# A change to a kernel

A Trainium2 kernel in Tile. Each change is traced through the code before it is run; then its result is given, and at the end why.

## The inputs

The reference program's inputs, by name, type and shape:

~~~text
L0_attn_x: float32 [32, 256, 128]
L0_attn_Wkqv: float32 [16, 128, 264]
L0_attn_bkqv: float32 [16, 264]
L0_attn_Wp: float32 [128, 128]
L0_attn_bp: float32 [128]
L0_ffn_gate_w: float32 [16, 128]
L0_ffn_e_bias: float32 [16]
L0_ffn_gate_proj: float32 [16, 64, 128]
L0_ffn_up_proj: float32 [16, 64, 128]
L0_ffn_down_proj: float32 [16, 128, 64]
L0_ffn_shared_gate_w: float32 [64, 128]
L0_ffn_shared_up_w: float32 [64, 128]
L0_ffn_shared_down_w: float32 [128, 64]
L1_attn_wq: float32 [128, 128]
L1_attn_wk: float32 [128, 128]
L1_attn_wv: float32 [128, 128]
L1_attn_wo: float32 [128, 128]
L1_ffn_w1: float32 [128, 512]
L1_ffn_b1: float32 [512]
L1_ffn_w2: float32 [512, 128]
L1_ffn_b2: float32 [128]
~~~

## The kernel

This version passes the check below. Parts that the changes do not touch are left out, as marked.

~~~python
import math
from contextlib import ExitStack
import concourse.bass as bass
import concourse.tile as tile
from concourse import mybir
from concourse._compat import with_exitstack
from concourse.masks import make_identity
F32 = mybir.dt.float32
BF16 = mybir.dt.bfloat16
AF = mybir.ActivationFunctionType
ALU = mybir.AluOpType
AX = mybir.AxisListType
PSUM = bass.MemoryType.PSUM
P = 128
B, N, D = 32, 256, 128
T = B * N
TG = 4
GT = TG * P
NG = T // GT
QUAD = 4
EPS = 1e-5
H = 16
DH = D // H
ROWS = 32
HG = P // ROWS
NHG = H // HG
# ... lines 27 to 32 left out
class Net:
    def __init__(self, ctx, tc, w, out):
        self.tc, self.nc, self.w, self.out = tc, tc.nc, w, out
        nc = self.nc
        self.const = const = ctx.enter_context(tc.tile_pool(name="const", bufs=1))
        self.ident = const.tile([P, P], F32, name="ident")
        make_identity(nc, self.ident)
        self.eps = const.tile([P, 1], F32, name="eps")
        nc.gpsimd.memset(self.eps, EPS)
        self.xg = []
        x = w["x"]
        for g in range(NG):
            t = const.tile([P, TG, D], F32, name=f"x{g}")
            eng = nc.sync if g % 2 == 0 else nc.gpsimd
            eng.dma_start(out=t, in_=x[g * GT : (g + 1) * GT, :].rearrange("(t p) d -> p t d", p=P))
            self.xg.append(t)
# ... lines 49 to 58 left out
    def stats(self, pool, quad):
        nc = self.nc
        n = QUAD * TG
        mv = pool.tile([P, n, 2], F32, tag="mv", name=f"mv{quad}")
        for i in range(n):
            st = pool.tile([P, nc.vector.BN_STATS_DIM], F32, tag="st", bufs=4, name=f"st{quad}_{i}")
            nc.vector.bn_stats(st, self.xg[quad * QUAD + i // TG][:, i % TG, :])
            nc.vector.bn_aggr(mv[:, i, :], st)
        rstd = pool.tile([P, n], F32, tag="rstd", name=f"rstd{quad}")
        nc.scalar.activation(rstd, mv[:, :, 1], AF.Sqrt, bias=self.eps)
        nc.vector.reciprocal(rstd, rstd)
        return mv, rstd
    def normed(self, pool, psum, tag, g, mv, rstd, bufs=2):
        nc = self.nc
        xn = pool.tile([P, TG, D], F32, tag="xn", bufs=2, name=f"xn{g}")
        for t in range(TG):
            i = (g % QUAD) * TG + t
            nc.vector.tensor_scalar(
                xn[:, t, :], self.xg[g][:, t, :], mv[:, i, 0:1], rstd[:, i : i + 1], ALU.subtract, ALU.mult
            )
        ps = psum.tile([P, GT], F32, tag=tag, name=f"xnT_ps{g}")
        for t in range(TG):
            nc.tensor.transpose(ps[:, t * P : (t + 1) * P], xn[:, t, :], self.ident)
        xT = pool.tile([P, GT], F32, tag="xT", bufs=bufs, name=f"xT{g}")
        nc.scalar.copy(xT, ps)
        return xT
    def add_transposed(self, pool, psum, tag, g, yT):
        nc = self.nc
        ps = psum.tile([P, TG, D], F32, tag=tag, name=f"y_ps{g}")
        for t in range(TG):
            nc.tensor.transpose(ps[:, t, :], yT[:, t * P : (t + 1) * P], self.ident)
        nc.vector.tensor_add(self.xg[g], ps, self.xg[g])
    def value_tiles(self, pool, n):
        nc = self.nc
        tiles = []
        for i in range(2):
            va = pool.tile([P, n, H, ROWS], F32, name=f"va{i}")
            nc.gpsimd.memset(va, 0.0)
            nc.gpsimd.memset(va[:, :, :, DH : DH + 1], 1.0)
            tiles.append(va)
        return tiles
    def causal_attention(self, prep):
        nc, tc = self.nc, self.tc
        scale = 1.0 / math.sqrt(D)
        with (
            tc.tile_pool(name="a0w", bufs=1) as wp,
            tc.tile_pool(name="a0", bufs=2) as pool,
            tc.tile_pool(name="a0ps", bufs=2, space=PSUM) as psum,
        ):
            w_v = wp.tile([P, D], F32, name="w_v")
            m_all = wp.tile([P, H, D], F32, name="m_all")
            m_bias = wp.tile([P, H], F32, name="m_bias")
            c_w = wp.tile([P, H], F32, name="c_w")
# ... lines 112 to 115 left out
            mask = wp.tile([P, N], F32, name="mask")
            nc.gpsimd.memset(mask, 0.0)
            nc.gpsimd.affine_select(
                out=mask, in_=mask, pattern=[[-1, N]], compare_op=ALU.is_ge,
                fill=MASKED, base=P, channel_multiplier=1,
            )
            vas = self.value_tiles(wp, TG)
            w_p = self.load(wp, "wp")
            halves = []
            for i in range(2):
                half = [
                    pool.tile([P, HG, N], F32, tag=t, bufs=3, name=f"{n}{i}").rearrange("p h (l d) -> p (h l) d", l=2)
                    for t, n in (("p1", "wq"), ("pa", "wk"))
                ]
                for h in range(0, H // 2, HG):
                    for x, n, eng in zip(half, ("wq", "wk"), (nc.scalar, nc.sync)):
                        o = i * H // 2 + h
                        eng.dma_start(out=x[:, h : h + HG], in_=self.w[n][:, o : o + HG])
                halves.append(half)
            bk, bq = self.load(wp, "bk"), self.load(wp, "bq")
            nc.scalar.dma_start(out=w_v, in_=self.w["wv"])
            vecs = psum.tile([P, 3, H], F32, tag="pj", name="vecs")
            for h in range(0, H, HG):
                wq, wk = (x[:, h % (H // 2) : h % (H // 2) + HG] for x in halves[h // (H // 2)])
                ps = psum.tile([P, HG, D], F32, tag="s", bufs=3, name=f"m_ps{h}")
                for j in range(HG):
                    nc.tensor.matmul(ps[:, j], wq[:, j], wk[:, j], start=True, stop=True)
                nc.scalar.copy(m_all[:, h : h + HG], ps)
            for h in range(H):
                wq, wk = (x[:, h % (H // 2)] for x in halves[h // (H // 2)])
                nc.tensor.matmul(vecs[:, 0, h : h + 1], wk, bq[:, h : h + 1], start=True, stop=True)
                nc.tensor.matmul(vecs[:, 1, h : h + 1], wq, bk[:, h : h + 1], start=True, stop=True)
            bb = wp.tile([P, H], F32, name="bb")
            nc.vector.tensor_mul(bb, bq, bk)
            nc.tensor.matmul(vecs[:, 2], ones, bb, start=True, stop=True)
# ... lines 151 to 187 stand in the diff
                hs = slice(hg * HG, (hg + 1) * HG)
                lo = pool.tile([P, 2, HG], F32, tag="lo", bufs=3, name=f"lo_{name}")
                p0 = pool.tile([P, HG, P], F32, tag="p0", bufs=3, name=f"p0_{name}")
                p1 = pool.tile([P, HG, N], F32, tag="p1", bufs=3, name=f"p1_{name}")
                def masked(out, x, m, accum):
                    nc.vector.tensor_tensor_reduce(
                        out=out, in0=x, in1=m, scale=-scale, scalar=3e38, op0=ALU.add, op1=ALU.min, accum_out=accum
                    )
                s0 = psum.tile([P, HG, P], F32, tag="s", bufs=3, name=f"s0_{name}")
                for j in range(HG):
# ... lines 198 to 203 stand in the diff
                        nc.tensor.matmul(
                            s[:, l], tT[:, j + l, o + P : o + N], xT[:, o : o + N], start=True, stop=True
# ... lines 206 to 233 stand in the diff
                va = G["va"]
                for _, _, i, pa, pb in pair:
                    for k in range(2):
                        for j in range(HG):
                            nc.tensor.matmul(
                                av[j * ROWS : (j + 1) * ROWS, i, k * P :], va[:, 2 * i + k, hg * HG + j, :],
# ... lines 240 to 248 stand in the diff
                        nc.tensor.transpose(
                            o_ps[:, hg * HG : (hg + 1) * HG, :].rearrange("p h r -> p (h r)"),
                            oT[:, hg, (2 * i + k) * P : (2 * i + k + 1) * P],
                            self.ident,
                        )
# ... lines 254 to 306 stand in the diff
        self.gate_w, self.e_bias = self.load(keep, "gate_w", nc.gpsimd), self.load_row(keep, "e_bias")
        self.before = {}
        for m in (NE, ng):
            self.before[m] = keep.tile([P, m, m], F32, name=f"before{m}")
            nc.gpsimd.memset(self.before[m], 1.0)
            nc.gpsimd.affine_select(
                out=self.before[m], in_=self.before[m], pattern=[[1, m], [-1, m]], compare_op=ALU.is_gt,
                fill=0.0, base=0, channel_multiplier=0,
            )
        self.xt = [dram.tile([P, GT], F32, name=f"xt{g}") for g in range(NG)]
        self.rows = [dram.tile([NE, GT], F32, name=f"rows{g}") for g in range(NG)]
# ... lines 318 to 320 left out
    def preparation(self, quad, pool, psum, tag):
        nc = self.nc
        n = QUAD * TG
        ng = NE // NPG
        groups = range(quad * QUAD, (quad + 1) * QUAD)
        def tile_of(name, shape):
            return pool.tile(shape, F32, tag=name, name=f"{name}{quad}")
        mv, rstd = tile_of("rmv", [P, n, 2]), tile_of("rrstd", [P, n])
        s, c = tile_of("score", [P, n, NE]), tile_of("choice", [P, n, NE])
        wt = tile_of("wt", [P, n, NE])
        def statistics(g):
            for t in range(TG):
                st = pool.tile([P, nc.vector.BN_STATS_DIM], F32, tag="rst", bufs=2, name=f"rst{g}_{t}")
                nc.vector.bn_stats(st, self.xg[g][:, t, :])
                nc.vector.bn_aggr(mv[:, (g % QUAD) * TG + t, :], st)
# ... lines 336 to 354 stand in the diff
                    logits[:, t, :], xT[:, t * P : (t + 1) * P], self.gate_w, start=True, stop=True
                )
            part = slice((g % QUAD) * TG, (g % QUAD + 1) * TG)
            nc.scalar.activation(s[:, part], logits, AF.Tanh, scale=0.5)
        def compare(part, x, m, out, name):
            k = part.stop - part.start
            a = x[:, part].unsqueeze(3).to_broadcast([P, k, m, m])
            b = x[:, part].unsqueeze(2).to_broadcast([P, k, m, m])
            gt = pool.tile([P, k, m, m], F32, tag=f"gt{m}", name=f"gt{name}")
            nc.vector.tensor_tensor(gt, b, a, ALU.is_gt)
# ... lines 365 to 369 left out
        def best_groups():
            nc.vector.tensor_scalar(s, s, 0.5, 0.5, ALU.mult, ALU.add)
            nc.vector.tensor_add(c, s, self.e_bias.unsqueeze(1).to_broadcast([P, n, NE]))
            c4 = c.rearrange("p n (g e) -> p (n g) e", e=NPG)
            hi, lo = tile_of("rhi", [P, n * ng, 2]), tile_of("rlo", [P, n * ng, 2])
            nc.vector.tensor_tensor(hi, c4[:, :, 0:2], c4[:, :, 2:4], ALU.max)
            nc.vector.tensor_tensor(lo, c4[:, :, 0:2], c4[:, :, 2:4], ALU.min)
# ... lines 377 to 379 left out
            nc.vector.tensor_tensor(lom, lo[:, :, 0:1], lo[:, :, 1:2], ALU.max)
# ... lines 381 to 389 left out
        def weights(g):
            part = slice((g % QUAD) * TG, (g % QUAD + 1) * TG)
            rank = pool.tile([P, n, NE], F32, tag="rank", name=f"rank{g}")
            compare(part, c, NE, rank, f"e{g}")
            w = wt[:, part]
            nc.vector.scalar_tensor_tensor(w, rank[:, part], TOP_K - 0.5, s[:, part], ALU.is_lt, ALU.mult)
            tot = pool.tile([P, TG, 1], F32, tag="tot", name=f"tot{g}")
            nc.vector.tensor_reduce(tot, w, AX.X, ALU.add)
            nc.vector.tensor_scalar(tot, tot, 1e-20, None, ALU.add)
            nc.vector.reciprocal(tot, tot)
            nc.vector.scalar_tensor_tensor(w, w, SCALING, tot.to_broadcast([P, TG, NE]), ALU.mult, ALU.mult)
        def turned(g):
            ps = psum.tile([NE, GT], F32, tag=tag, name=f"wT_ps{g}")
            for t in range(TG):
                nc.tensor.transpose(ps[:, t * P : (t + 1) * P], wt[:, (g % QUAD) * TG + t, :], self.ident)
            wT = pool.tile([NE, GT], F32, tag="wT", name=f"wT{g}")
            nc.scalar.copy(wT, ps)
            nc.sync.dma_start(out=self.rows[g], in_=wT)
# ... lines 408 to 415 stand in the diff
        self.xc = [dram.tile([P, GT], F32, name=f"xc{g}") for g in range(NG)]
        self.rv = keep.tile([P, NG, TG], F32, name="rv")
        self.ra = keep.tile([P, NG, TG, 2, H], F32, name="ra")
        self.ends = keep.tile([P, 2, NG], F32, name="ends")
        self.flag = keep.tile([1, 1], mybir.dt.int32, name="flag")
    def survey(self, pool, psum, g):
        nc = self.nc
        mv = pool.tile([P, TG, 2], F32, tag="smv", name=f"smv{g}")
        xn = pool.tile([P, TG, D], F32, tag="sxn", bufs=1, name=f"sxn{g}")
        for t in range(TG):
            st = pool.tile([P, nc.vector.BN_STATS_DIM], F32, tag="sst", bufs=4, name=f"sst{g}_{t}")
            nc.vector.bn_stats(st, self.xg[g][:, t, :])
            nc.vector.bn_aggr(mv[:, t, :], st)
            nc.gpsimd.tensor_scalar(xn[:, t, :], self.xg[g][:, t, :], mv[:, t, 0:1], None, ALU.subtract)
        rv = self.rv[:, g]
        nc.vector.tensor_scalar(rv, mv[:, :, 1], EPS, None, ALU.add)
        nc.vector.reciprocal(rv, rv)
        ps = psum.tile([P, GT], F32, tag="w", name=f"xc_ps{g}")
        for t in range(TG):
            nc.tensor.transpose(ps[:, t * P : (t + 1) * P], xn[:, t, :], self.ident)
        xc = pool.tile([P, GT], F32, tag="sxc", name=f"sxc{g}")
        nc.scalar.copy(xc, ps)
        nc.sync.dma_start(out=self.xc[g], in_=xc)
        n2 = pool.tile([P, TG, 2 * H], F32, tag="sn2", name=f"sn2_{g}")
        for i in range(2):
            qk = psum.tile([P, 2, 2 * D], F32, tag="w", name=f"sqk{g}_{i}")
# ... lines 442 to 446 left out
            sq = pool.tile([P, 2, 2 * D], F32, tag="ssq", bufs=1, name=f"ssq{g}_{i}")
            nc.scalar.activation(sq, qk, AF.Square)
            nc.vector.tensor_reduce(
                n2[:, 2 * i : 2 * i + 2], sq.rearrange("p t (h d) -> p t h d", d=DH), AX.X, ALU.add
# ... lines 451 to 455 left out
        nc.vector.tensor_scalar(ra, n2, -1.0, 1.0, ALU.mult, ALU.add)
        nc.vector.reciprocal(ra, ra)
    def survey_result(self, pool, psum):
# ... lines 459 to 466 left out
        ps = psum.tile([1, P], F32, tag="w", name="flag_ps")
        nc.tensor.transpose(ps, least, self.ident)
        nc.vector.tensor_reduce(self.flag, ps, AX.X, ALU.min)
    def experts(self, prep):
        nc, tc = self.nc, self.tc
        NCH = NE * INTER // P
        w_g, w_u, w_d, s_g, s_u, s_d = (self.w_e[n] for n in ("w_g", "w_u", "w_d", "s_g", "s_u", "s_d"))
        with (
            tc.tile_pool(name="mo", bufs=2) as pool,
            tc.tile_pool(name="mops", bufs=2, space=PSUM) as psum,
        ):
            def fetched(g):
                xT = pool.tile([P, GT], F32, tag="xT", bufs=3, name=f"bxT{g}")
                nc.sync.dma_start(out=xT, in_=self.xt[g])
                wb = pool.tile([P, NCH, GT], F32, tag="wb", bufs=3, name=f"wb{g}")
                rows = self.rows[g].rearrange("(c e) t -> e c t", e=2)
                for c in range(0, NCH, 1 if g == 0 else NCH):
                    cs = slice(c, c + 1 if g == 0 else NCH)
                    for e in range(2):
                        nc.sync.dma_start(
                            out=wb[e * INTER : (e + 1) * INTER, cs], in_=rows[e, cs].partition_broadcast(INTER)
                        )
                return xT, wb
            pieces = self.preparation(NG // QUAD - 1, prep, psum, "w")
            ready = fetched(0)
            for g in range(NG):
                xT, wb = ready
                y_ps = psum.tile([P, GT], F32, tag="y", name=f"y_ps{g}")
                for c in range(NCH + 1):
                    if c == 1 and g + 1 < NG:
# ... lines 497 to 502 left out
                    g_ps = psum.tile([P, GT], F32, tag="g", name=f"g_ps{g}_{c}")
                    nc.tensor.matmul(g_ps[:m, :], wg, xT, start=True, stop=True)
                    u_ps = psum.tile([P, GT], F32, tag="u", name=f"u_ps{g}_{c}")
                    nc.tensor.matmul(u_ps[:m, :], wu, xT, start=True, stop=True)
                    act = pool.tile([P, GT], F32, tag="act", bufs=3, name=f"act{g}_{c}")
# ... lines 508 to 512 left out
                    if c % 2 == 1 and pieces:
                        pieces.pop(0)()
                yT = pool.tile([P, GT], F32, tag="yT", name=f"yT{g}")
                nc.scalar.copy(yT, y_ps)
# ... lines 517 to 519 left out
    def queue_after(self, ins, last):
        if last is not None:
            self.tc.add_manual_dep(
                ins.ins, last.ins.name,
# ... lines 524 to 527 left out
    def hyperbolic_attention(self):
# ... lines 529 to 533 left out
        with (
            tc.tile_pool(name="a1w", bufs=1) as wp,
            tc.tile_pool(name="a1", bufs=2) as pool,
            tc.tile_pool(name="a1ps", bufs=2, space=PSUM) as psum,
        ):
            w_qkv, w_o = self.load(wp, "w_qkv"), self.load(wp, "w_o")
            nc.vector.tensor_scalar(w_qkv[:, D : 2 * D], w_qkv[:, D : 2 * D], -4.0, None, ALU.mult)
            vas = []
            for i in range(3):
                va = wp.tile([P, 2, H, ROWS], F32, name=f"va{i}")
                nc.gpsimd.memset(va, 0.0)
                nc.gpsimd.memset(va[:, :, :, DH : DH + 1], 1.0)
                vas.append(va)
# ... lines 547 to 555 left out
            nc.vector.reduce_sum(
                row_of[:, 0:HG], self.ident.rearrange("p (h r) -> p h r", h=HG)[:, :, PART:USED], axis=AX.X
            )
            nc.vector.reduce_sum(only_b, row_of[:, 0:HG], axis=AX.X)
            nc.vector.tensor_scalar(only_a, only_b, -1.0, 1.0, ALU.mult, ALU.add)
            def front(b, xT):
                o = (b % 2) * N
                qk = psum.tile([P, 2, 2, D], F32, tag="m", name=f"qk{b}")
                v_ps = psum.tile([P, 2, D], F32, tag="m", name=f"v1_ps{b}")
                for t in range(2):
                    xt = xT[:, o + t * P : o + (t + 1) * P]
                    nc.tensor.matmul(qk[:, t, :, :], xt, w_qkv[:, 0 : 2 * D], start=True, stop=True)
                    nc.tensor.matmul(v_ps[:, t, :], xt, w_qkv[:, 2 * D :], start=True, stop=True)
                va = vas[b % 3]
                heads = qk.rearrange("p t s (h d) -> p t s h d", h=H)
                nc.vector.tensor_scalar(
                    qa[:, :, :, 0:DH], heads[:, :, 0], LIMIT, -LIMIT, ALU.min, ALU.max
                )
                nc.vector.tensor_scalar(
                    ka[:, :, :, 0:DH], heads[:, :, 1], 4 * LIMIT, -4 * LIMIT, ALU.min, ALU.max
                )
                nc.scalar.copy(va[:, :, :, 0:DH], v_ps.rearrange("p t (h d) -> p t h d", h=H))
                sq = pool.tile([P, 2, 2, H, DH], F32, tag="sq", bufs=1, name=f"sq{b}")
                for s, x in enumerate((qa, ka)):
                    nc.gpsimd.tensor_mul(sq[:, s], x[:, :, :, 0:DH], x[:, :, :, 0:DH])
                n2 = pool.tile([P, 2, 2, H], F32, tag="n2", bufs=1, name=f"n2_{b}")
                nc.vector.tensor_reduce(n2, sq, AX.X, ALU.add)
                nc.gpsimd.tensor_scalar(n2[:, 1], n2[:, 1], 1.0 / 16, None, ALU.mult)
                a = pool.tile([P, 2, 2, H], F32, tag="a", bufs=1, name=f"a{b}")
                pairs = [x.rearrange("p s t (g k i) -> p (s t g) k i", k=2, i=2) for x in (a, n2)]
                for k in range(2):
                    nc.gpsimd.tensor_scalar(
                        pairs[0][:, :, k], pairs[1][:, :, 1 - k], -1.0, 1.0, ALU.mult, ALU.add
                    )
                r = pool.tile([P, 2, 2, H], F32, tag="r", bufs=1, name=f"r{b}")
                nc.gpsimd.tensor_scalar(r, a, 0.0, 1e-19, ALU.is_equal, ALU.mult)
                nc.gpsimd.tensor_add(r, r, a)
                nc.vector.reciprocal(r, r)
# ... lines 594 to 598 left out
                nc.gpsimd.tensor_scalar(qa[:, :, :, 11:12], col(r, 0), -1.0, 0.0, ALU.mult, ALU.max)
                nc.gpsimd.tensor_scalar(qa[:, :, :, 12:13], col(a, 0), 0.0, FAR, ALU.is_ge, ALU.mult)
# ... lines 601 to 606 left out
            def turn(b):
                qA = pool.tile([P, NHG, N], F32, tag="qA", name=f"qA{b}")
                qB = pool.tile([P, NHG, N], F32, tag="qB", name=f"qB{b}")
                kT = pool.tile([P, NHG, N], F32, tag="kT", name=f"kT1_{b}")
                for x in (ka, qa):
                    for hg in range(0, NHG, 2):
                        ps = psum.tile([P, 2, N], F32, tag="m", name=f"T1_ps{b}_{hg}")
                        for j in range(2):
                            for t in range(2):
                                nc.tensor.transpose(
                                    ps[:, j, t * P : (t + 1) * P],
                                    x[:, t, (hg + j) * HG : (hg + j + 1) * HG, :].rearrange("p h r -> p (h r)"),
                                    self.ident,
                                )
                        if x is ka:
                            nc.vector.tensor_copy(kT[:, hg : hg + 2], ps)
                        else:
                            nc.scalar.mul(qA[:, hg : hg + 2], ps, only_a)
                            if hg:
                                nc.vector.tensor_scalar(qB[:, hg : hg + 2], ps, only_b, None, ALU.mult)
                            else:
                                nc.scalar.mul(qB[:, hg : hg + 2], ps, only_b)
                return qA, qB, kT
            def pair(b, hg, j, rows_of, tt):
# ... lines 631 to 652 left out
            def mix(b, hg, c, va, oT):
                av = psum.tile([P, N], F32, tag="m", name=f"av1_{b}_{hg}")
                for kc in range(2):
                    for j in range(HG):
                        nc.tensor.matmul(
                            av[j * ROWS : (j + 1) * ROWS, :], va[:, kc, hg * HG + j, :], c[:, j, kc, :],
                            start=kc == 0, stop=kc == 1,
                        )
                if hg % 2:
                    nc.vector.tensor_copy(oT[:, hg, :], av)
                else:
                    nc.scalar.copy(oT[:, hg, :], av)
            def merge(b, oT):
                g, t0 = b // 2, b % 2 * 2
                sa = pool.tile([P, 2, H, DH], F32, tag="sa", name=f"sa1_{b}")
# ... lines 668 to 678 left out
                sT_ps = psum.tile([P, N], F32, tag="m", name=f"sT1_ps{b}")
# ... lines 680 to 683 left out
                sT = pool.tile([P, N], F32, tag="sT", name=f"sT1_{b}")
                nc.scalar.copy(sT, sT_ps)
                pr = psum.tile([P, 2, D], F32, tag="m", name=f"pr1_{b}")
# ... lines 687 to 691 left out
            def statistics(quad):
                nonlocal acts
                n = QUAD * TG
                mv = pool.tile([P, n, 2], F32, tag="mv", name=f"mv{quad}")
                for i in range(n):
                    st = pool.tile([P, nc.vector.BN_STATS_DIM], F32, tag="st", bufs=4, name=f"st{quad}_{i}")
                    nc.vector.bn_stats(st, self.xg[quad * QUAD + i // TG][:, i % TG, :])
                    nc.vector.bn_aggr(mv[:, i, :], st)
                rstd = pool.tile([P, n], F32, tag="rstd", name=f"rstd{quad}")
                acts = self.queue_after(nc.scalar.activation(rstd, mv[:, :, 1], AF.Sqrt, bias=self.eps), acts)
                nc.vector.reciprocal(rstd, rstd)
                return mv, rstd
# ... lines 704 to 709 left out
            stat = statistics(0)
            va_of = {0: begin(0)}
            rows_of = turn(0)
            last = None
            for b in range(B + 1):
                tts, vs = [], []
                if b + 1 < B and (b + 1) % (2 * QUAD) == 0:
                    stat = statistics((b + 1) // (2 * QUAD))
                if last:
# ... lines 719 to 727 left out
                    oT = pool.tile([P, NHG, N], F32, tag="oT", bufs=1, name=f"oT1_{b - 1}")
# ... lines 729 to 748 left out
                if b < B:
                    last = (tts, vs)
                    rows_of = next_rows if b + 1 < B else None
    def far_attention(self):
        nc, tc = self.nc, self.tc
        w_qkv, w_o = self.w_qkv, self.w_o
        with (
            tc.tile_pool(name="a2w", bufs=1) as wp,
            tc.tile_pool(name="a2", bufs=2) as pool,
            tc.tile_pool(name="a2ps", bufs=2, space=PSUM) as psum,
        ):
            vas = []
            for i in range(3):
                va = wp.tile([P, 2, H, ROWS], F32, name=f"fva{i}")
# ... lines 763 to 769 left out
            rstd = wp.tile([P, NG, TG], F32, name="frstd")
# ... lines 771 to 805 left out
            def values(b):
                g, ts = chunks(b)
                v_ps = psum.tile([P, 2, D], F32, tag="m", name=f"fv_ps{b}")
                for t in range(2):
                    i = ts.start + t
                    nc.tensor.matmul(
                        v_ps[:, t], xcs[g][:, i * P : (i + 1) * P], w_qkv[:, 2 * D :], start=True, stop=True
                    )
                def scaled_values():
                    for t in range(2):
                        nc.scalar.mul(
                            vas[b % 3][:, t, :, 0:DH], v_ps[:, t].rearrange("p (h d) -> p h d", h=H),
                            rstd[:, g, ts.start + t : ts.start + t + 1],
                        )
                return scaled_values
            def turned(b, x, hg):
                ps = psum.tile([P, 2, N], F32, tag="m", name=f"fT_ps{b}_{hg}")
                for j in range(2):
                    for t in range(2):
                        nc.tensor.transpose(
                            ps[:, j, t * P : (t + 1) * P],
                            x[:, t, (hg + j) * HG : (hg + j + 1) * HG, :].rearrange("p h r -> p (h r)"),
                            self.ident,
                        )
                return ps
            def row_tiles(b):
                return [pool.tile([P, NHG, N], F32, tag=t, name=f"f{t}{b}") for t in ("qT", "kT")]
            def scores(b, hg, rows_of):
                qT, kT = rows_of
                tiles = [psum.tile([P, 2, 2, N], F32, tag="sc", bufs=3, name=f"fs{b}_{hg}_{i}") for i in range(2)]
                for kc in range(2):
                    for j in range(HG):
                        rows = slice(j * ROWS, (j + 1) * ROWS)
                        nc.tensor.matmul(
                            tiles[j // 2][:, j % 2, kc], kT[rows, hg, kc * P : (kc + 1) * P], qT[rows, hg],
                            start=True, stop=True,
                        )
                return tiles
# ... lines 844 to 847 left out
            def mixed(b, hg, c):
                av = psum.tile([P, N], F32, tag="m", name=f"fav{b}_{hg}")
                va = vas[b % 3]
# ... lines 851 to 857 left out
            def outputs(b, k, sa):
# ... lines 859 to 865 left out
                def divided():
                    rs = pool.tile([P, H, 1], F32, tag="rs", name=f"frs{b}_{k}")
                    nc.vector.reciprocal(rs, o_ps[:, :, DH : DH + 1])
                    nc.vector.tensor_mul(sa[:, k], o_ps[:, :, 0:DH], rs.to_broadcast([P, H, DH]))
# ... lines 870 to 877 left out
            def projected(b, sT):
                g, ts = chunks(b)
                pr = psum.tile([P, 2, D], F32, tag="m", name=f"fpr{b}")
                for k in range(2):
                    nc.tensor.matmul(pr[:, k, :], sT[:, k * P : (k + 1) * P], w_o, start=True, stop=True)
                x = self.xg[g][:, ts, :]
                return lambda: nc.vector.tensor_add(x, pr, x)
# ... lines 885 to 903 left out
            def run():
# ... lines 905 to 914 left out
                for b in range(B + 2):
# ... lines 916 to 920 left out
                        oTs[pv[2]] = pool.tile([P, NHG, N], F32, tag="oT", name=f"foT{pv[2]}")
                    if pp:
                        sa = pool.tile([P, 2, H, DH], F32, tag="sa", name=f"fsa{pp[2]}")
                        sT = pool.tile([P, N], F32, tag="sT", name=f"fsT{pp[2]}")
                    if b % 2 == 0 and b + 2 < B:
                        centred(b // 2 + 1)
                    def first(s):
                        if now:
                            tts.append(pool.tile([P, HG, 2, N], F32, tag="tt", bufs=6, name=f"ft{b}_{s}"))
                            vs.append(pool.tile([P, HG, 2, N], F32, tag="v", bufs=7, name=f"fv{b}_{s}"))
                            clamped(tiles[0], tts[s], vs[s], 0)
                    def second(s):
                        nonlocal tiles
                        if now:
                            old = tiles
                            if s + 1 < NHG:
                                tiles = scores(b, s + 1, rows_of)
                            elif ahead is not None:
                                tiles = scores(ahead, 0, next_rows)
                            clamped(old[1], tts[s], vs[s], 1)
# ... lines 941 to 1006 left out
    def feed_forward(self):
        nc, tc = self.nc, self.tc
        NCH = WIDTH // P
        with (
            tc.tile_pool(name="ffw", bufs=1) as wp,
            tc.tile_pool(name="ff", bufs=2) as pool,
            tc.tile_pool(name="ffps", bufs=2, space=PSUM) as psum,
        ):
            w1, b1, w2, b2 = (self.load(wp, n) for n in ("w1", "b1", "w2", "b2"))
            for g in range(NG):
                if g % QUAD == 0:
                    mv, rstd = self.stats(pool, g // QUAD)
                xT = self.normed(pool, psum, "m", g, mv, rstd)
# ... lines 1020 to 1035 left out
def tile_net(ctx: ExitStack, tc: tile.TileContext, w: dict[str, bass.AP], out: bass.AP):
    net = Net(ctx, tc, w, out)
    with (
        tc.tile_pool(name="keep", bufs=1) as keep,
        tc.tile_pool(name="keepdr", bufs=1, space=bass.MemoryType.DRAM) as dram,
    ):
        with tc.tile_pool(name="ew", bufs=1) as ew, tc.tile_pool(name="prep", bufs=1) as prep:
# ... lines 1043 to 1097 left out
~~~

## The check

Each version is built for the chip and then run in the instruction-level simulator with its race detector on. The run must end, and the outputs must be finite and agree with the reference within bounds. A version can fail by a data race, a semaphore race, a deadlock, NaN or inf, wrong values, a read of memory that it has not written, or a refusal by the build. The simulator fills memory that was never written with NaN and refuses most reads of bytes that still belong to an earlier tile. Tile gives a tile its slot at its first write; tiles of one tag take their slots in the order in which the code first writes them, while other ready work may be reordered; a deadlock over slots is found when the kernel is built. The race detector takes semaphore waits and drains, with what follows from them, as order. Queue order serves between TensorE's matmuls and transposes, except in the row-tile case below; on another engine it does not order a compute instruction's write after an earlier compute instruction's read, whatever the distance. It also counts as data races, when nothing orders them, two engines on one PSUM bank and 32-partition quadrant, reads included; two matmuls from different row tiles of one tiling mode into one bank and quadrant; and two Pool instructions in which different Q7 cores both read or both write the same 16 partitions, the cores being counted from each operand's start partition. A wait on an engine's compute instruction covers its earlier compute instructions. Most reads of SBUF or PSUM bytes last written under another tensor's name are refused, padding included.

## Change 1, to the kernel above

~~~diff
--- before.py
+++ after.py
@@ -151,37 +151,67 @@
             nc.vector.tensor_copy(m_bias, vecs[:, 0])
             nc.vector.tensor_copy(c_w, vecs[:, 1])
             nc.vector.tensor_copy(c_0, vecs[:, 2])
-            def group(g):
-                xT = self.normed(pool, psum, "pj", g, *stat)
+            stat = {}
+            def statistics(g):
+                q = g // QUAD
+                if q not in stat:
+                    stat[q] = [
+                        pool.tile([P, QUAD * TG] + x, F32, tag=n, name=f"{n}{q}") for n, x in (("mv", [2]), ("rstd", []))
+                    ]
+                for t in range(TG):
+                    st = pool.tile([P, nc.vector.BN_STATS_DIM], F32, tag="st", bufs=4, name=f"st{g}_{t}")
+                    nc.vector.bn_stats(st, self.xg[g][:, t, :])
+                    nc.vector.bn_aggr(stat[q][0][:, (g % QUAD) * TG + t, :], st)
+            def deviations(q):
+                mv, rstd = stat[q]
+                nc.scalar.activation(rstd, mv[:, :, 1], AF.Sqrt, bias=self.eps)
+                nc.vector.reciprocal(rstd, rstd)
+            def normed(g):
+                mv, rstd = stat[g // QUAD]
+                xn = pool.tile([P, TG, D], F32, tag="xn", bufs=2, name=f"xn{g}")
+                for t in range(TG):
+                    i = (g % QUAD) * TG + t
+                    nc.vector.tensor_scalar(
+                        xn[:, t, :], self.xg[g][:, t, :], mv[:, i, 0:1], rstd[:, i : i + 1], ALU.subtract, ALU.mult
+                    )
                 nc.gpsimd.tensor_add(
                     self.xg[g], self.xg[g], bp.unsqueeze(1).to_broadcast([P, TG, D])
                 )
+                oT = pool.tile([P, NHG, GT], F32, tag="oT", name=f"oT{g}")
+                groups[g] = {"g": g, "xn": xn, "va": vas[g % 2], "oT": oT}
+            def tokens(g):
+                ps = psum.tile([P, GT], F32, tag="pj", name=f"xnT_ps{g}")
+                for t in range(TG):
+                    nc.tensor.transpose(ps[:, t * P : (t + 1) * P], groups[g]["xn"][:, t, :], self.ident)
+                xT = groups[g]["xT"] = pool.tile([P, GT], F32, tag="xT", name=f"xT{g}")
+                nc.scalar.copy(xT, ps)
+            def values(g):
+                G = groups[g]
                 v_ps = psum.tile([P, TG, D], F32, tag="pj", name=f"v_ps{g}")
-                c_ps = psum.tile([P, TG, H], F32, tag="pj", name=f"c_ps{g}")
                 for t in range(TG):
-                    xt = xT[:, t * P : (t + 1) * P]
-                    nc.tensor.matmul(v_ps[:, t, :], xt, w_v, start=True, stop=True)
-                    nc.tensor.matmul(c_ps[:, t, :], xt, c_w, start=True, stop=True)
-                va = vas[g % 2]
+                    nc.tensor.matmul(v_ps[:, t, :], G["xT"][:, t * P : (t + 1) * P], w_v, start=True, stop=True)
                 nc.vector.tensor_add(
-                    va[:, :, :, 0:DH],
+                    G["va"][:, :, :, 0:DH],
                     v_ps.rearrange("p t (h d) -> p t h d", h=H),
                     bv.rearrange("p (h d) -> p h d", h=H).unsqueeze(1).to_broadcast([P, TG, H, DH]),
                 )
-                cs = pool.tile([P, TG, H], F32, tag="cs", name=f"cs{g}")
+            def constants(g):
+                G = groups[g]
+                c_ps = psum.tile([P, TG, H], F32, tag="pj", name=f"c_ps{g}")
+                for t in range(TG):
+                    nc.tensor.matmul(c_ps[:, t, :], G["xT"][:, t * P : (t + 1) * P], c_w, start=True, stop=True)
+                cs = G["cs"] = pool.tile([P, TG, H], F32, tag="cs", name=f"cs{g}")
                 nc.vector.tensor_add(cs, c_ps, c_0.unsqueeze(1).to_broadcast([P, TG, H]))
                 nc.vector.tensor_scalar(cs, cs, scale, None, ALU.mult)
-                oT = pool.tile([P, NHG, GT], F32, tag="oT", name=f"oT{g}")
-                return {"g": g, "xT": xT, "va": va, "cs": cs, "oT": oT}
-            def queries(G, hg):
-                tT = pool.tile([P, HG, GT], F32, tag="tT", bufs=3, name=f"tT{G['g']}_{hg}")
-                for j in range(HG):
+            def queries(G, hg, js):
+                if js[0] == 0:
+                    tTs[G["g"], hg] = pool.tile([P, HG, GT], F32, tag="tT", bufs=3, name=f"tT{G['g']}_{hg}")
+                for j in js:
                     h = hg * HG + j
                     ps = psum.tile([P, GT], F32, tag="pj", name=f"t_ps{G['g']}_{h}")
                     nc.tensor.matmul(ps, m_all[:, h], G["xT"], start=True, stop=True)
-                    nc.scalar.activation(tT[:, j], ps, AF.Identity, bias=m_bias[:, h : h + 1])
-                return tT
-            def scores(G, hg, i, tT):
+                    nc.scalar.activation(tTs[G["g"], hg][:, j], ps, AF.Identity, bias=m_bias[:, h : h + 1])
+            def scores(G, hg, i, tT, between):
                 name = f"{G['g']}_{hg}_{i}"
                 o = i * N
                 xT = G["xT"]
@@ -198,6 +228,7 @@
                     nc.tensor.matmul(s0[:, j], tT[:, j, o : o + P], xT[:, o : o + P], start=True, stop=True)
                 for j in range(HG):
                     masked(p0[:, j], s0[:, j], mask[:, P:], lo[:, 0, j : j + 1])
+                between[0]()
                 for j in range(0, HG, 2):
                     s = psum.tile([P, 2, N], F32, tag="s", bufs=3, name=f"s1_{name}_{j}")
                     for l in range(2):
@@ -206,28 +237,32 @@
                         )
                     for l in range(2):
                         masked(p1[:, j + l], s[:, l], mask, lo[:, 1, j + l : j + l + 1])
+                    between[1 + j // 2]()
                 cs = G["cs"][:, 2 * i : 2 * i + 2, hs]
                 nc.vector.tensor_sub(lo, lo, cs)
                 nc.vector.tensor_add(lo, lo, cs)
-                for j in range(HG):
-                    nc.scalar.activation(p0[:, j], p0[:, j], AF.Exp, bias=lo[:, 0, j : j + 1], scale=-1.0)
-                for j in range(HG):
-                    nc.scalar.activation(p1[:, j], p1[:, j], AF.Exp, bias=lo[:, 1, j : j + 1], scale=-1.0)
+                for j in range(0, HG, 2):
+                    for p, c in ((p0, 0), (p1, 1)):
+                        for l in (j, j + 1):
+                            nc.scalar.activation(
+                                p[:, l], p[:, l], AF.Exp, bias=lo[:, c, l : l + 1], scale=-1.0
+                            )
                 return p0, p1
             def turn(name, p0, p1):
                 pa = pool.tile([P, HG, N], F32, tag="pa", bufs=3, name=f"pa_{name}")
                 pb = pool.tile([P, HG, P], F32, tag="pb", bufs=3, name=f"pb_{name}")
-                for j in range(0, HG, 2):
+                def first(j, copy):
                     ps = psum.tile([P, 2, N], F32, tag="pT", name=f"pa_ps_{name}_{j}")
                     for l in range(2):
                         nc.tensor.transpose(ps[:, l, 0:P], p0[:, j + l], self.ident)
                         nc.tensor.transpose(ps[:, l, P:], p1[:, j + l, 0:P], self.ident)
-                    (nc.scalar.copy if j else nc.vector.tensor_copy)(pa[:, j : j + 2], ps)
-                ps = psum.tile([P, HG, P], F32, tag="pT", name=f"pb_ps_{name}")
-                for j in range(HG):
-                    nc.tensor.transpose(ps[:, j], p1[:, j, P:], self.ident)
-                nc.vector.tensor_copy(pb, ps)
-                return pa, pb
+                    copy(pa[:, j : j + 2], ps)
+                def second():
+                    ps = psum.tile([P, HG, P], F32, tag="pT", name=f"pb_ps_{name}")
+                    for j in range(HG):
+                        nc.tensor.transpose(ps[:, j], p1[:, j, P:], self.ident)
+                    nc.vector.tensor_copy(pb, ps)
+                return (pa, pb), (lambda: first(0, nc.vector.tensor_copy), lambda: first(2, nc.scalar.copy), second)
             def mix(pair):
                 G, hg = pair[0][:2]
                 av = psum.tile([P, 2, N], F32, tag="av", bufs=1, name=f"av{G['g']}_{hg}")
@@ -240,9 +275,9 @@
                                 pb[:, j] if k else pa[:, j], start=k == 0, stop=k == 1,
                             )
                 nc.scalar.copy(G["oT"][:, hg], av.rearrange("p i n -> p (i n)"))
-            def merge(G, i):
+            def divided(G, i):
                 g, oT = G["g"], G["oT"]
-                sa = pool.tile([P, 2, H, DH], F32, tag="sa", name=f"sa{g}_{i}")
+                sa = G["sa", i] = pool.tile([P, 2, H, DH], F32, tag="sa", name=f"sa{g}_{i}")
                 for k in range(2):
                     o_ps = psum.tile([P, H, ROWS], F32, tag="pj", name=f"o_ps{g}_{i}_{k}")
                     for hg in range(NHG):
@@ -254,53 +289,86 @@
                     rs = pool.tile([P, H, 1], F32, tag="rs", name=f"rs{g}_{i}_{k}")
                     nc.vector.reciprocal(rs, o_ps[:, :, DH : DH + 1])
                     nc.vector.tensor_mul(sa[:, k], o_ps[:, :, 0:DH], rs.to_broadcast([P, H, DH]))
-                sT_ps = psum.tile([P, N], F32, tag="pj", name=f"sT_ps{g}_{i}")
-                for k in range(2):
-                    nc.tensor.transpose(
-                        sT_ps[:, k * P : (k + 1) * P], sa[:, k].rearrange("p h d -> p (h d)"), self.ident
-                    )
-                sT = pool.tile([P, N], F32, tag="sT", name=f"sT{g}_{i}")
+            def turned_back(G):
+                sT_ps = psum.tile([P, GT], F32, tag="pj", name=f"sT_ps{G['g']}")
+                for i in range(2):
+                    for k in range(2):
+                        nc.tensor.transpose(
+                            sT_ps[:, (2 * i + k) * P : (2 * i + k + 1) * P],
+                            G["sa", i][:, k].rearrange("p h d -> p (h d)"), self.ident,
+                        )
+                sT = G["sT"] = pool.tile([P, GT], F32, tag="sT", bufs=1, name=f"sT{G['g']}")
                 nc.scalar.copy(sT, sT_ps)
-                pr = psum.tile([P, 2, D], F32, tag="pj", name=f"pr{g}_{i}")
-                for k in range(2):
-                    nc.tensor.matmul(pr[:, k, :], sT[:, k * P : (k + 1) * P], w_p, start=True, stop=True)
-                x = self.xg[g][:, 2 * i : 2 * i + 2, :]
+            def projected(G):
+                pr = psum.tile([P, TG, D], F32, tag="pj", name=f"pr{G['g']}")
+                for t in range(TG):
+                    nc.tensor.matmul(pr[:, t, :], G["sT"][:, t * P : (t + 1) * P], w_p, start=True, stop=True)
+                x = self.xg[G["g"]]
                 nc.vector.tensor_add(x, pr, x)
-            stat = self.stats(pool, 0)
             units = [(g, hg, i) for g in range(NG) for hg in range(NHG) for i in range(2)]
-            groups, tTs = {0: group(0)}, {}
-            tTs[0, 0] = queries(groups[0], 0)
-            turned, scored, pieces = [], None, []
-            for n in range(len(units) + 2):
+            per = NHG * 2
+            last = len(units)
+            groups, tTs, pieces, pair = {}, {}, [], []
+            at = [[] for _ in range(last + 2)]
+            for g in range(1, NG):
+                for f, n in ((normed, 7), (tokens, 6), (values, 4), (constants, 2)):
+                    at[g * per - n].append(lambda f=f, g=g: f(g))
+            for g in range(QUAD, NG):
+                at[g // QUAD * QUAD * per - 12 + g % QUAD].append(lambda g=g: statistics(g))
+            for q in range(1, NG // QUAD):
+                at[q * QUAD * per - 8].append(lambda q=q: deviations(q))
+            for g in range(NG - 1):
+                n = (g + 1) * per
+                at[n + 2].append(lambda g=g: divided(groups[g], 0))
+                at[n + 4].append(lambda g=g: divided(groups[g], 1))
+                at[n + 6].append(lambda g=g: turned_back(groups[g]))
+                at[n + 8].append(lambda g=g: projected(groups[g]))
+                if (g + 1) % QUAD == 0:
+                    at[n + 8].append(lambda g=g: pieces.extend(self.preparation(g // QUAD, prep, psum, "pj")))
+            def step(n, scored):
+                later = units[n + 2] if n + 2 < last else None
+                if later:
+                    queries(groups[later[0]], later[1], (2 * later[2], 2 * later[2] + 1))
+                half, between = None, (lambda: None,) * 3
+                if scored:
+                    G, hg, i, p0, p1 = scored
+                    half, between = turn(f"{G['g']}_{hg}_{i}", p0, p1)
+                new = None
+                if n < last:
+                    g, hg, i = units[n]
+                    new = (groups[g], hg, i, *scores(groups[g], hg, i, tTs[g, hg], between))
+                else:
+                    for f in between:
+                        f()
+                if len(pair) == 2:
+                    mix(pair)
+                    pair.clear()
+                if half:
+                    pair.append((G, hg, i, *half))
+                for f in at[n]:
+                    f()
                 if pieces:
                     pieces.pop(0)()
-                later = units[n + 4] if n + 4 < len(units) else None
-                if later and later[1:] == (0, 0):
-                    if later[0] % QUAD == 0:
-                        stat = self.stats(pool, later[0] // QUAD)
-                    groups[later[0]] = group(later[0])
-                new, half = None, None
-                if n < len(units):
-                    g, hg, i = units[n]
-                    new = (groups[g], hg, i, *scores(groups[g], hg, i, tTs[g, hg]))
-                if scored:
-                    G, hg, i, p0, p1 = scored
-                    half = (G, hg, i, *turn(f"{G['g']}_{hg}_{i}", p0, p1))
-                later = units[n + 2] if n + 2 < len(units) else None
-                if later and later[2] == 0:
-                    tTs[later[:2]] = queries(groups[later[0]], later[1])
-                if len(turned) == 2:
-                    mix(turned)
-                    if turned[0][1] == NHG - 1:
-                        for i in range(2):
-                            merge(turned[0][0], i)
-                        g = turned[0][0]["g"]
-                        if (g + 1) % QUAD == 0 and g + 1 < NG:
-                            pieces += self.preparation(g // QUAD, prep, psum, "pj")
-                    turned = []
-                if half:
-                    turned.append(half)
-                scored = new
+                return new
+            for g in range(QUAD):
+                statistics(g)
+            deviations(0)
+            normed(0)
+            tokens(0)
+            for js in ((0, 1), (2, 3)):
+                queries(groups[0], 0, js)
+            values(0)
+            constants(0)
+            scored = None
+            with tc.manual_schedule(engines={mybir.EngineType.PE}):
+                for n in range(last + 1):
+                    scored = step(n, scored)
+            step(last + 1, None)
+            G = groups[NG - 1]
+            for i in range(2):
+                divided(G, i)
+            turned_back(G)
+            projected(G)
     def routing_tiles(self, keep, dram):
         nc = self.nc
         ng = NE // NPG
@@ -336,19 +404,23 @@
         def deviations():
             nc.scalar.activation(rstd, mv[:, :, 1], AF.Sqrt, bias=self.eps)
             nc.vector.reciprocal(rstd, rstd)
-        def scored(g):
-            xn = pool.tile([P, TG, D], F32, tag="rxn", name=f"rxn{g}")
+        parts = {}
+        def normed(g):
+            xn = parts["xn"] = pool.tile([P, TG, D], F32, tag="rxn", name=f"rxn{g}")
             for t in range(TG):
                 i = (g % QUAD) * TG + t
                 nc.gpsimd.tensor_scalar(
                     xn[:, t, :], self.xg[g][:, t, :], mv[:, i, 0:1], rstd[:, i : i + 1], ALU.subtract, ALU.mult
                 )
+        def tokens(g):
             ps = psum.tile([P, GT], F32, tag=tag, name=f"rxT_ps{g}")
             for t in range(TG):
-                nc.tensor.transpose(ps[:, t * P : (t + 1) * P], xn[:, t, :], self.ident)
-            xT = pool.tile([P, GT], F32, tag="rxT", name=f"rxT{g}")
+                nc.tensor.transpose(ps[:, t * P : (t + 1) * P], parts["xn"][:, t, :], self.ident)
+            xT = parts["xT"] = pool.tile([P, GT], F32, tag="rxT", name=f"rxT{g}")
             nc.scalar.copy(xT, ps)
             nc.sync.dma_start(out=self.xt[g], in_=xT)
+        def scored(g):
+            xT = parts["xT"]
             logits = psum.tile([P, TG, NE], F32, tag=tag, name=f"logits{g}")
             for t in range(TG):
                 nc.tensor.matmul(
@@ -408,8 +480,9 @@
         def each(f):
             return [lambda g=g: f(g) for g in groups]
         return [
-            *each(statistics), deviations, *each(scored), best_groups,
-            *(f for g in groups for f in ((lambda g=g: weights(g)), (lambda g=g: turned(g)))),
+            *each(statistics), deviations,
+            *(lambda f=f, g=g: f(g) for g in groups for f in (normed, tokens, scored)), best_groups,
+            *(lambda f=f, g=g: f(g) for g in groups for f in (weights, turned)),
         ]
     def survey_tiles(self, keep, dram):
         self.w_qkv, self.w_o = self.load(keep, "w_qkv", self.nc.sync), self.load(keep, "w_o", self.nc.sync)
~~~

### Trace

1. The hunks, in order.
   - Hunk 1 (151 on): `group` becomes `statistics`, `deviations`, `normed`, `tokens`, `values`, `constants`. Tags are mv, rstd, st, xn, xT, cs, oT, and PSUM tag pj. `queries` fills half a tT tile per call.
   - Hunk 2: `scores` calls `between[0]()` after s0.
   - Hunk 3: `between[1 + j // 2]()` follows each s1 tile, the Exp order changes, and `turn` returns (pa, pb) plus three closures on tag pT.
   - Hunk 4: `merge` becomes `divided`, storing `G["sa", i]`.
   - Hunk 5: `turned_back` and `projected` work on whole groups (sT [P, 512], bufs=1). The main loop becomes the table `at`, `step(n, scored)`, and a manual PE schedule.
   - Hunks 6 and 7: `scored` in `preparation` is split into `normed`, `tokens`, `scored`, sharing `parts`, and the piece list grows.

2. Sizes. T = 8192, GT = 512, NG = 16, NHG = 4, so `per` = 8 and `last` = 128, and `at` has 130 entries (0 to 129). The smallest index is `at[g * per - n]` with g=1, n=7, which is 1. The largest is `at[n + 8]` with g=14: 120 + 8 = 128. No index wraps or overruns.

3. Are statistics ready before use? For q=1, `statistics(4..7)` stand at 32 - 12 + 0..3 = 20..23, `deviations(1)` at 24 and `normed(4)` at 25. `normed(3)`, the last reader of quad 0, is at 17, and the tags have two slots. `normed(g)` adds bp to `xg[g]` only after that group's statistics. This closes.

4. Group data. `tokens(g)` is at 8g-6, `values(g)` at 8g-4, `constants(g)` at 8g-2. The first queries of g run in step 8g-2, since `units[n + 2]` is then (g,0,0), and `scores` reads cs at step 8g. The xT slot of g-2 was last read at step 8g-9. `vas[g % 2]` was last read by group g-2 in the mix at 8(g-2)+9 = 8g-7, before the write at 8g-4. This closes.

5. tT: `queries` makes the tile when `js[0] == 0`. Step 0 has later = (0,1,0) with heads 4 and 5; step 1 has (0,1,1) with heads 6 and 7. The tile is read in steps 2 and 3. Tile (0,0) is filled before the loop. Three slots suffice: tile k lives in steps 2k-2 to 2k+1, and tile k+3 starts at 2k+4.

6. Can the fixed PE order block on a slot? PSUM holds s 3, pj 2, pT 2, av 1, which is 8 banks, as each tile fits one bank. In code order every pj and pT tile is evacuated inside the function that fills it. pa and pb of a unit are written one step after its scores; the pair mixes at step n+3 for even unit n, before the fourth pa is written. oT(g+2) is first written at 8g+19, after `divided(g, 1)` at 8g+12. sT has one slot and is read by `projected` two steps later. No slot waits on a later instruction in code order, so no cycle appears.

7. Preparation pieces: 4 + 1 + 12 + 1 + 8 = 26. They are queued at 40, 72 and 104; the last batch pops in steps 104 to 129, which just fits. `parts["xn"]` and `parts["xT"]` are replaced only after `scored(g)` has run, since the list goes (normed, tokens, scored) per g. `tokens` writes xT before `scored` reads it. This closes.

8. `step` itself: which names does `pair.append` carry? When `scored` is set, the line `G, hg, i, p0, p1 = scored` binds the previous unit. Later in the same call `g, hg, i = units[n]` rebinds `hg` and `i` to the current unit. Then comes `pair.append((G, hg, i, *half))`. `G` is still the old unit's, but `hg` and `i` are now those of unit n. The old loop unpacked `scored` after `scores`, so it did not have this.

9. First trips. Step 0: scored is None. Step 1: unit 0 = (0,0,0) is turned, then `units[1]` = (0,0,1) rebinds, and the entry says hg=0, i=1. Step 2: unit 1 is turned, `units[2]` = (0,1,0) rebinds, and the entry says hg=1, i=0. Step 3: `mix` takes `G, hg = pair[0][:2]`, so hg=0, which is right. The loop `for _, _, i, pa, pb in pair` then uses i=1 with unit 0's probabilities and i=0 with unit 1's. Both halves of av are written, but each sequence's weights meet the other's values through `va[:, 2 * i + k, ...]`, and the result lands in the other's columns. The numbers are finite and wrong.

10. Middle trip, units 64 and 65 of g=8: entries made in steps 65 and 66 carry i=1 and i=0, the same swap. hg comes from the first entry and is right, since units 2m and 2m+1 share it.

11. Last trip. Mixes fall on odd steps. Step 127 mixes the entries of steps 125 and 126 and clears the list. It then appends unit 126 with `units[127]` = (15,3,1), so i=1. Step 128 has `n < last` false, so nothing rebinds; unit 127 is appended with its own i=1. Step 129 mixes a pair whose two entries both have i=1.

12. In that mix, the matmuls go to `av[j * ROWS : (j + 1) * ROWS, i, k * P :]` with i=1 only, twice over. `av[:, 0]`, the first 1024 bytes per partition of the bank, is never written for the tile av15_3. Then `nc.scalar.copy(G["oT"][:, hg], av.rearrange("p i n -> p (i n)"))` reads the whole tile. Tag av has bufs=1, so those bytes were last written as av15_2. The check refuses most reads of bytes last written under another tensor's name.

13. Could anything write that half? A matmul's `first_mm` clears bits over its zero region and not data, as the Trainium skill's page "PSUM — Partial Sum Buffer" states, so the i=1 matmuls leave the bytes of i=0 as they were. Nothing else writes av. The finding stands.

14. Remaining places. `(lambda: None,) * 3` is a tuple of three callables, so step 0 is sound. In step 129 `scored` is None and `between` is the empty set, so that step only mixes and pops the last piece. `turned_back` writes 512 fp32 columns, one bank. The new operands sit on engines that reach them: Pool touches only SBUF here, and the PSUM readers are VectorE and ScalarE.

15. Weighing. One cause, the rebinding of `hg` and `i`, has two effects. The swapped halves from step 3 on give finite wrong values, seen only when the outputs are compared. The final pair leaves half of av unwritten, and the ScalarE copy in step 129 reads it on any schedule, which stops the run before any comparison. The forecast is a read of bytes that still belong to an earlier tile, with wrong values behind it.

Verdict before the run: it reads memory that it has not written, or goes out of bounds (chance of passing: 2 in 100).

### Result

The version read memory that it had not written, or went out of bounds.

~~~text
RuntimeError: Attempt to read data for psum tensor av15_3_10973 (id: 1266) accessed memory that's potentially conflicting with
  - av15_2_10906 (line 268, id: 1260)
~~~

## Why change 1 failed

Another version passed the same check. Against the failing version:

~~~diff
--- before.py
+++ after.py
@@ -332,7 +332,8 @@
                 half, between = None, (lambda: None,) * 3
                 if scored:
                     G, hg, i, p0, p1 = scored
-                    half, between = turn(f"{G['g']}_{hg}_{i}", p0, p1)
+                    turned, between = turn(f"{G['g']}_{hg}_{i}", p0, p1)
+                    half = (G, hg, i, *turned)
                 new = None
                 if n < last:
                     g, hg, i = units[n]
@@ -344,7 +345,7 @@
                     mix(pair)
                     pair.clear()
                 if half:
-                    pair.append((G, hg, i, *half))
+                    pair.append(half)
                 for f in at[n]:
                     f()
                 if pieces:
@@ -361,9 +362,8 @@
             constants(0)
             scored = None
             with tc.manual_schedule(engines={mybir.EngineType.PE}):
-                for n in range(last + 1):
+                for n in range(last + 2):
                     scored = step(n, scored)
-            step(last + 1, None)
             G = groups[NG - 1]
             for i in range(2):
                 divided(G, i)
~~~

In `step`, `G, hg, i, p0, p1 = scored` binds the previous unit's indices. Later in the same call `g, hg, i = units[n]` overwrites `hg` and `i`, and `pair.append((G, hg, i, *half))` then stores the previous unit's tiles under the current unit's indices.

With 128 units, the entry made in step 127 holds unit 126 but takes i=1 from `units[127]`. In step 128 `n < last` is false, so nothing rebinds, and unit 127 keeps its own i=1. Step 129 mixes two entries with i=1. Every matmul goes to `av[j * ROWS : (j + 1) * ROWS, 1, k * P :]`, so `av[:, 0]` of av15_3 is never written. `nc.scalar.copy(G["oT"][:, hg], av.rearrange("p i n -> p (i n)"))` reads the whole tile; tag av has `bufs=1`, so that half still belongs to av15_2. The message names this pair. The deciding rule is the check's own: most reads of bytes that still belong to an earlier tile are refused.

The cure is `half = (G, hg, i, *turned)`, built before the rebinding, with `pair.append(half)`. Widening the loop to `last + 2` only brings the last step under the manual schedule.

A chip would be harmed, by the code itself: the copy takes stale sums for half of the last group's last heads, and earlier pairs apply each sequence's attention weights to the other sequence's values, in the other's columns (not run).

The trace in hindsight. The forecast was right. Steps 8 and 11 decided it: the rebinding, then two entries with i=1 in the last mix; step 12 carried it to the av15_3 and av15_2 of the message. Step 14 is false where it says "`between` is the empty set": when `scored` is None, `(lambda: None,) * 3` gives three callables that do nothing, as that step's own first sentence says. Step 14's "pops the last piece" holds: 26 pieces from step 104 end at 129. The result settles that the last pair reaches the read. The swapped halves of steps 9 and 10 were not seen in any output; the passing version lacks them, since its tuple is built before `units[n]` is unpacked.

To carry over. When separate loop stages are merged into one function, check whether indices unpacked for the earlier item are rebound for the current one before their last use, and run the final trip, where the rebinding is skipped.
